# A change to a kernel

A Trainium2 kernel in raw Bass. Each change is traced through the code before it is run; then its result is given, and at the end why.

## The inputs

From the reference program:

~~~python
kernel_name = 'mk_vit_tower_cls_d2_tok_img1024_r4_d69e80'
~~~

The reference program's inputs, by name, type and shape:

~~~text
x: float32 [8, 512, 256, 4]
cls_tok: float32 [1, 1, 256]
L0_tok_weight: float32 [256, 4]
L0_tok_weighted_sum: float32 [256, 256]
L0_attn_sf_w: float32 [256, 256]
L0_attn_sf_b: float32 [256]
L0_attn_mask: float32 [256, 256]
L0_attn_wq: float32 [256, 256]
L0_attn_bq: float32 [256]
L0_attn_wk: float32 [256, 256]
L0_attn_bk: float32 [256]
L0_attn_wv: float32 [256, 256]
L0_attn_bv: float32 [256]
L0_attn_wo: float32 [256, 256]
L0_attn_bo: float32 [256]
L0_attn_ff1_w: float32 [1024, 256]
L0_attn_ff1_b: float32 [1024]
L0_attn_ff2_w: float32 [256, 1024]
L0_attn_ff2_b: float32 [256]
L0_attn_g1: float32 [256]
L0_attn_b1: float32 [256]
L0_attn_g2: float32 [256]
L0_attn_b2: float32 [256]
L0_attn_g3: float32 [256]
L0_attn_b3: float32 [256]
L0_ffn_w_gate: float32 [704, 256]
L0_ffn_w_up: float32 [704, 256]
L0_ffn_w_down: float32 [256, 704]
L1_attn_w_in: float32 [1024, 256]
L1_attn_b_in: float32 [1024]
L1_attn_w_conv: float32 [512, 1, 4]
L1_attn_b_conv: float32 [512]
L1_attn_w_xproj: float32 [32, 512]
L1_attn_w_dt: float32 [16, 512]
L1_attn_b_dt: float32 [16]
L1_attn_w_out: float32 [256, 512]
L1_ffn_W_qkv: float32 [256, 768]
L1_ffn_b_qkv: float32 [768]
L1_ffn_W_gate: float32 [256, 8]
L1_ffn_b_gate: float32 [8]
L1_ffn_W_experts: float32 [8, 256, 256]
L1_ffn_b_experts: float32 [8, 256]
~~~

## The kernel

This version passes the check below. Parts that the changes do not touch are left out, as marked.

~~~python
import concourse.bass as bass
from concourse import mybir
from contextlib import ExitStack
import numpy as np
FP32 = mybir.dt.float32
BF16 = mybir.dt.bfloat16
U32 = mybir.dt.uint32
ALU = mybir.AluOpType
ACT = mybir.ActivationFunctionType
AX = mybir.AxisListType.X
P = 128
B, S, D, DP1 = 8, 512, 256, 4
KD = D // P
NH, HD = 16, 16
# ... lines 15 to 18 left out
E = 8
TB = S // P
NT = 1 + B * TB
# ... lines 22 to 43 left out
def past(eng, sem, value):
    if not isinstance(value, int) or value > 0:
        eng.wait_ge(sem, value)
class Chain:
    def __init__(self, eng, sem, base=0):
        self.eng, self.sem, self.base, self.n = eng, sem, base, 0
    def did(self, ins):
        ins.then_inc(self.sem, 1)
        self.n += 1
    def wait(self):
        self.eng.wait_ge(self.sem, self.base + self.n)
    def link(self, ins):
        self.did(ins)
        self.wait()
class Area:
    def __init__(self, nc, name, owed=(), owes=None):
        self.nc, self.name, self.ctx, self.used, self.owed, self.owes = nc, name, ExitStack(), [], owed, owes
# ... lines 61 to 63 left out
    def sem(self, name):
        self.used.append(self.nc.alloc_semaphore(f"{self.name}_{name}"))
        return self.used[-1]
# ... lines 67 to 78 left out
def col(env, name, k=0):
# ... lines 80 to 83 left out
        self.region, self.sem, self.at, self.loads = region, sem, 0, []
# ... lines 85 to 114 left out
def pass_constants(nc, env, io):
    a = Area(nc, "const", owes=env.owed)
    with a.ctx:
        s_in = a.sem("in")
        s_zero = a.sem("zero")
# ... lines 120 to 140 left out
def pass_tokens(nc, env, io):
    a = Area(nc, "tok", owes=env.owed)
    KT = DP1 * KD
    ps = env.ps
    with a.ctx:
# ... lines 146 to 159 left out
        t1 = a.sb("t1", [P, 4])
        s_w, s_fold, s_bias, s_wr, s_bc = (a.sem(n) for n in ("w", "fold", "bias", "wr", "bc"))
# ... lines 162 to 294 left out
class Norm:
    def __init__(self, nc, env, a):
        self.nc, self.env = nc, env
# ... lines 298 to 305 left out
        nc, env = self.nc, self.env
# ... lines 307 to 313 left out
        nc, env = self.nc, self.env
# ... lines 315 to 318 left out
    def apply(self, dve, src, s, u, s_T):
# ... lines 320 to 322 left out
        self.nc.vector.tensor_scalar(self.z[:, u, :], src, self.mv[:, u, 0:1], self.rs[:, u:u + 1],
                                     ALU.subtract, ALU.mult).then_inc(self.s_z, 1)
QK_W = 4 * P
SLOTS = 6
RUNS = ((0, 3), (3, 2), (5, 1))
HG = 4
NG = NH // HG
HALF = NH // 2
# ... lines 331 to 334 left out
def load_stacks(sp, io, m, b, qs, ks, sem, runs=RUNS):
    for at, n in runs:
        rows = slice(0, 2 * HD * n, 2) if at == 0 else slice(2 * HD * (at - 3) + 1, 2 * HD * (at - 3 + n), 2)
# ... lines 338 to 341 left out
def pass_qkv(nc, env, io):
    a = Area(nc, "qkv", owes=env.owed)
    ps = env.ps
    with a.ctx:
# ... lines 346 to 352 left out
        rest = a.sb("rest", [P, 2, QK_W])
        parts = a.sb("parts", [P, 2, 2, SLOTS, P], BF16)
        ln = Norm(nc, env, a)
        s_rep, s_pb, s_bias, s_fold, s_kbd = (a.sem(n) for n in ("rep", "pb", "bias", "fold", "kbd"))
        s_T, s_zT, s_qk, s_v, s_qkf, s_p0, s_rest, s_p1, s_p2, s_va, s_c, s_cls = (
            a.sem(n) for n in ("T", "zT", "qk", "v", "qkf", "p0", "rest", "p1", "p2", "va", "c", "cls"))
        s_out, s_vout, s_cout = a.sems("out", 2), a.sems("vout", 2), a.sems("cout", 2)
        s_took = a.sem("took")
# ... lines 361 to 364 left out
        s_clsp, c_cls, s_v0p, c_v0, s_diag, s_zero = (a.sem(n) for n in ("clsp", "c_cls", "v0p", "c_v0", "diag", "zero"))
# ... lines 366 to 369 left out
        def _(sp):
# ... lines 371 to 374 left out
            def first_loads(s):
                if s == 8:
                    ahead.load_mask(sp, io)
                    sp.wait_ge(s_diag, 16 * 6)
                    sp.wait_ge(s_zero, 1)
# ... lines 380 to 392 left out
            def class_value_rows():
                sp.wait_ge(env.s_blank, 32)
                sp.wait_ge(s_v0p, 1)
                for c in range(3):
                    for half in range(2):
                        sp.dma_start(io["diag_parts"][c, 0:1, half, :].rearrange("b (h x) -> b h x", h=HALF)[:, :, 0:HD + 1],
                                     v0p[:, c, half * HALF * (HD + 1):(half + 1) * HALF * (HD + 1)]
                                     .rearrange("b (h d) -> b h d", d=HD + 1)).then_inc(s_diag, 16)
            for s, u, n in tiles():
                sp.wait_ge(s_p2, s + 1)
                sp.dma_start(io["qk_parts"][:, :, :, s, :].rearrange("m j p t -> p (m j) t"),
                             parts[:, u, :, :, :].rearrange("p m j t -> p (m j) t")).then_inc(s_out[u], 16)
# ... lines 405 to 420 left out
        def _(pe):
# ... lines 422 to 429 left out
            nc.tensor.matmul(ps[:, 6, 0:D], env.ones[0:1, 0:P], bv, start=False, stop=True).then_inc(s_pb, 1)
# ... lines 431 to 475 left out
        def _(act):
# ... lines 477 to 485 left out
            def take_qk(s, u, n):
# ... lines 487 to 501 left out
                nc.scalar.copy(part_of(parts, u, 0), by_block(qkf[:, u, :])).then_inc(s_p0, 1)
            def take_class(b):
# ... lines 504 to 507 left out
                nc.scalar.activation(cls_p[:, b % 2, 0, :], ps[0:NH, 6 + b % 2, :], ACT.Relu).then_inc(s_cls, 1)
# ... lines 509 to 517 left out
        def _(pool):
# ... lines 519 to 522 left out
            def class_value():
# ... lines 524 to 526 left out
                pool.sem_inc(s_took, 1)
                ch.link(nc.gpsimd.tensor_copy(v0p[:, 0, :], row))
                pool.sem_inc(s_took, 1)
                ch.link(nc.gpsimd.tensor_tensor(v0r[:, :], row, v0p[:, 0, :], ALU.subtract))
                pool.sem_inc(s_took, 1)
                ch.link(nc.gpsimd.tensor_copy(v0p[:, 1, :], v0r[:, :]))
                pool.sem_inc(s_took, 1)
                nc.gpsimd.tensor_tensor(v0p[:, 2, :], v0r[:, :], v0p[:, 1, :], ALU.subtract).then_inc(s_v0p, 1)
                pool.wait_ge(s_v0p, 1)
                pool.sem_inc(s_took, 1)
            nc.gpsimd.memset(ahead.vb[:, :, :], 0.0).then_inc(s_zero, 1)
# ... lines 538 to 546 left out
        def _(dve):
# ... lines 548 to 563 left out
            def split(s, u):
                dve.wait_ge(s_p0, s + 1)
                past(dve, s_p2, s - 1)
                nc.vector.tensor_tensor(by_block(rest[:, u, :]), by_block(qkf[:, u, :]), part_of(parts, u, 0), ALU.subtract).then_inc(s_rest, 1)
                dve.wait_ge(s_rest, s + 1)
                nc.vector.tensor_copy(part_of(parts, u, 1), by_block(rest[:, u, :])).then_inc(s_p1, 1)
# ... lines 570 to 577 left out
            def class_part(b, i):
# ... lines 579 to 584 left out
                if i == 0:
                    nc.vector.tensor_tensor(rest_c, whole, part[:, 0, :], ALU.subtract).then_inc(c_cls, 1)
                elif i == 1:
                    nc.vector.tensor_copy(part[:, 1, :], rest_c).then_inc(c_cls, 1)
                else:
                    nc.vector.tensor_tensor(part[:, 2, :], rest_c, part[:, 1, :], ALU.subtract).then_inc(s_clsp, 1)
# ... lines 591 to 620 left out
    def load_stacks(self, sp, io, b, runs=RUNS):
        load_stacks(sp, io, self.n, b, self.qs, self.ks, self.s_stacks, runs)
    def load_values(self, sp, io, b):
        at, f = self.n * HALF * (HD + 1), HALF * (HD + 1)
# ... lines 625 to 632 left out
        self.first = Half(self.area, 0, self.s_stacks[0], self.s_values[0])
        self.causal = self.area.sb("causal", [P, S])
        self.vb = self.area.sb("vb", [NH * SLOTS, 2, HALF * 2 * HD], BF16)
# ... lines 636 to 639 left out
        for at, n in runs:
# ... lines 641 to 647 left out
        for at, n in RUNS:
# ... lines 649 to 652 left out
def pass_causal(nc, env, io):
    a = Area(nc, "causal", owes=env.owed)
    ps = env.ps
    R = HD * SLOTS
    with a.ctx:
        ahead = env.causal
        halves = [ahead.first, Half(a, 1, ahead.s_stacks[1], ahead.s_values[1])]
        s_stacks, s_values, s_const, causal, vb = ahead.s_stacks, ahead.s_values, ahead.s_const, ahead.causal, ahead.vb
# ... lines 661 to 668 left out
        s_w, s_z0, s_prod, s_c8 = (a.sem(n) for n in ("w", "z0", "prod", "c8"))
# ... lines 670 to 672 left out
        STEPS = NG * TB
# ... lines 674 to 679 left out
        def _(sp):
            halves[1].load_stacks(sp, io, 0)
            halves[1].load_values(sp, io, 0)
            sp.dma_start(v0[:, :], io["v_all"][0, 0:B, :]).then_inc(s_w, 16)
            env.ahead["mlp"].start(sp)
            for b in range(1, B):
                if b >= 2:
                    sp.wait_ge(s_pv, STEPS * (b - 2) + TB * (NG - 1) + 1)
                ahead.load_class(sp, io, b)
                for half in range(2):
                    sp.wait_ge(s_sc[HG - 1], STEPS * (b - 1) + STEPS // 2 * (half + 1))
                    halves[half].load_stacks(sp, io, b)
                    sp.wait_ge(s_pv, STEPS * (b - 1) + STEPS // 2 * (half + 1))
# ... lines 693 to 778 left out
        def _(pool):
            pool.wait_ge(s_const, CONSTS)
            for b in range(0, B):
                for g in range(NG):
                    for kt in range(TB):
                        for j in (0, 2):
                            pool.wait_ge(s_relu[j], STEPS * b + TB * g + kt + 1)
# ... lines 786 to 788 left out
        def _(dve):
# ... lines 790 to 792 left out
            dve.sem_inc(s_prod, 1)
# ... lines 794 to 806 left out
            def divide(b, g):
# ... lines 808 to 815 left out
                nc.vector.tensor_tensor(o.rearrange("p t (j d) -> p t j d", d=HD), sums[:, :, :, 0:HD],
                                        den[:, 1, :, :].rearrange("p t (j a) -> p t j a", a=1)
                                        .to_broadcast([P, TB, HG, HD]), ALU.mult).then_inc(s_o, 1)
# ... lines 819 to 827 left out
            dve.wait_ge(s_w, 16)
# ... lines 829 to 839 left out
        self.ch, self.val, self.spacing = ch, val, spacing
# ... lines 841 to 843 left out
def round_blocks(nc, rows, done):
    for q in rows:
        q.ch.did(nc.vector.tensor_reduce(q.top, q.x_blocks, AX, ALU.max, apply_absolute_value=True))
# ... lines 847 to 867 left out
    for q, sem in zip(rows, done):
        q.ch.wait()
        nc.vector.tensor_tensor(q.val, q.val, q.spacing, ALU.subtract).then_inc(sem, 1)
# ... lines 871 to 876 left out
        self.ch, self.val, self.spacing, self.gap = ch, val, spacing, gap
# ... lines 878 to 883 left out
        q.ch.did(nc.vector.tensor_reduce(q.top, q.x_blocks, AX, ALU.max, apply_absolute_value=True))
# ... lines 885 to 893 left out
    for q, sem in zip(rows, masked):
        q.ch.wait()
        nc.vector.tensor_scalar(q.spacing.bitcast(U32), q.val.bitcast(U32), 0x7F800000, None, ALU.bitwise_and).then_inc(sem, 1)
def snap_blocks(dve, nc, rows, gaps, done):
    for q, (sem, value) in zip(rows, gaps):
        dve.wait_ge(sem, value)
        q.ch.did(nc.vector.scalar_tensor_tensor(q.val, q.gap, MAGIC, q.val, ALU.add, ALU.add))
    for q, sem in zip(rows, done):
        q.ch.wait()
        nc.vector.scalar_tensor_tensor(q.val, q.val, MAGIC, q.gap, ALU.subtract, ALU.subtract).then_inc(sem, 1)
NLINKS = 5
def pass_mlp(nc, env, io):
    a = Area(nc, "mlp", owes=env.owed)
    ps = env.ps
    KF = FF // P
    T_O, T_Z, X2, FA, FB, F2 = range(6)
    with a.ctx:
# ... lines 911 to 924 left out
        s_A, s_oT, s_xb, s_B, s_x2, s_C, s_zT, s_fa, s_fb, s_ra, s_rb, s_F2, s_hx, s_h, c_pool = (
# ... lines 926 to 931 left out
        def _(pe):
# ... lines 933 to 939 left out
            def turn_o(s, u):
# ... lines 941 to 944 left out
                last.then_inc(s_A, 1)
# ... lines 946 to 988 left out
        def _(act):
# ... lines 990 to 996 left out
            for s, u, n in tiles():
                act.wait_ge(s_A, s + 1)
# ... lines 999 to 1067 left out
def pass_fp4(nc, env, io):
    a = Area(nc, "fp4", owed=env.owed)
    ps = env.ps
    GW = I4 // 2
    T_Z, G0, U0, T_H, DN = 0, 1, 3, 5, 7
    with a.ctx:
# ... lines 1074 to 1082 left out
        minus = a.sb("minus", [P, 2])
# ... lines 1084 to 1098 left out
        s_rs, s_z, s_zm, s_hm, s_zg, s_hg, c_rs, s_minus, s_free = (
            a.sem(n) for n in ("rsd", "zn", "zm", "hm", "zg", "hg", "c_rsd", "minus", "free"))
        block = a.block()
        @block.sync
        def _(sp):
# ... lines 1104 to 1109 left out
            for i in range(3):
                sp.dma_start(runs[:, i * n:(i + 1) * n, :], zero.to_broadcast([P, n, BLANK * D])).then_inc(env.s_blank_z, 16)
# ... lines 1112 to 1163 left out
        def _(act):
# ... lines 1165 to 1184 left out
            def gaps_h(s, u):
                act.wait_ge(s_hm, s + 1)
                nc.scalar.activation(hgap[:, u, :], hsp[:, u, :], ACT.Relu, bias=minus[:, 0:1], scale=MAGIC).then_inc(s_hg, 1)
            def gaps_z(s, u):
                act.wait_ge(s_zm, s + 1)
                nc.scalar.activation(zgap[:, u, :], zsp[:, u, :], ACT.Relu, bias=minus[:, 0:1], scale=MAGIC).then_inc(s_zg, 1)
# ... lines 1191 to 1216 left out
        def _(pool):
            def blocks(v):
                return v.rearrange("p (n k) -> p n k", k=BLK)
            def statistics(s, u):
# ... lines 1221 to 1224 left out
                nc.gpsimd.tensor_tensor(nm[:, u:u + 1], ln.mv[:, u, 0:1], minus[:, 1:2], ALU.mult).then_inc(c_rs, 1)
# ... lines 1226 to 1250 left out
        def _(dve):
# ... lines 1252 to 1254 left out
            nc.vector.memset(minus[:, 1:2], -1.0).then_inc(s_minus, 1)
# ... lines 1256 to 1299 left out
def pass_ssm_in(nc, env, io):
    a = Area(nc, "ssm", owes=env.owed)
    ps = env.ps
    X0, Z16, T0, PR = 0, 4, 5, 7
    H = DC - 1
    with a.ctx:
# ... lines 1306 to 1466 left out
        def _(dve):
# ... lines 1468 to 1504 left out
            dve.sem_inc(s_xb0, 1)
# ... lines 1506 to 1523 left out
def pass_experts(nc, env, io):
    a = Area(nc, "moe", owed=env.owed)
    ps = env.ps
# ... lines 1527 to 1530 left out
    NZ, NW, NY, NV, NQ, NS = 10, 2, 10, 4, 3, 6
# ... lines 1532 to 1534 left out
    with a.ctx:
# ... lines 1536 to 1554 left out
        rest = a.sb("rest", [P, 2, QK_W])
        parts = a.sb("parts", [P, NQ, 2, SLOTS, P], BF16)
# ... lines 1557 to 1573 left out
        after = room.rearrange("p a t -> p (a t)")[0:1, 0:2 * NSLOT * E].rearrange("p (n j e) -> p n j e", n=2, e=E)
# ... lines 1575 to 1594 left out
        s_u, s_e, s_l, s_m, s_a, s_ys, s_y0, s_h0, s_mm, s_h, c_dve = (
            a.sem(n) for n in ("u", "e", "l", "m", "a", "ysc", "y0s", "h0", "mm", "h", "c_dve"))
# ... lines 1597 to 1599 left out
        s_T, s_zT, s_g, s_mx, s_ex, s_qk, s_v, s_p0, s_rest, s_p1, s_p2, s_va = (
            a.sem(n) for n in ("T", "zTs", "gs", "mx", "exs", "qk", "vs", "p0", "rests", "p1", "p2", "va"))
        s_lg, s_chosen, s_count, s_place, s_all, s_n, c_g, c_p, c_n = (
            a.sem(n) for n in ("lgs", "chosens", "count", "places", "all", "n", "c_g", "c_p", "c_n"))
        s_slots, s_dT, s_dz, s_dW, s_dM, s_y, s_fsc, s_fmx, s_ones = (
            a.sem(n) for n in ("slots", "dT", "dz", "dW", "dM", "ys", "fsc", "fmx", "ones"))
# ... lines 1606 to 1623 left out
        def _(sp):
# ... lines 1625 to 1630 left out
            def parts_out(s):
                u = (s - 1) % NQ
                sp.wait_ge(s_p2, s)
                sp.dma_start(io["qk_parts"][:, :, :, s, :].rearrange("m j p t -> p (m j) t"),
                             parts[:, u, :, :, :].rearrange("p m j t -> p (m j) t")).then_inc(s_out[u], 16)
# ... lines 1636 to 1672 left out
        def _(pe):
# ... lines 1674 to 1812 left out
            def first_scores(i):
                heads, unit, h, t = env.heads, i // MAXIMA, i // TB % HALF, i % TB
                if i == MAXIMA:
                    pe.wait_ge(heads.s_load[1], LOADED)
                if i == 0:
                    pe.wait_ge(heads.s_load[0], LOADED)
# ... lines 1819 to 1822 left out
                nc.tensor.matmul(ps[:, MB[i % len(MB)], :], heads.qs[0:HD * SLOTS, unit, h, t * P:(t + 1) * P],
                                 heads.ks[0:HD * SLOTS, unit, h, :], start=True, stop=True).then_inc(s_fsc, 1)
# ... lines 1825 to 1832 left out
        def _(act):
# ... lines 1834 to 1838 left out
            nc.scalar.activation(t[:, EX, :], t[:, ABS, :], ACT.Exp, scale=-1.0).then_inc(s_e, 1)
            act.wait_ge(s_e, 1)
# ... lines 1841 to 1866 left out
            def second_part(s):
                act.wait_ge(s_rest, s)
                nc.scalar.copy(part_of(parts, (s - 1) % NQ, 1), by_block(rest[:, s % 2, :])).then_inc(s_p1, 1)
# ... lines 1870 to 1887 left out
            act.wait_ge(s_mx, 1)
            nc.scalar.activation(ex[:, :, :], ex[:, :, :], ACT.Exp).then_inc(s_ex, 1)
            act.wait_ge(s_slots, 1)
            for j in range(NSLOT):
# ... lines 1892 to 1897 left out
                if j >= 4 and j % 4 == 0 and j // 4 - 1 < 2 * HEAD_PIECES:
                    unit, piece = 1 + (j // 4 - 1) // HEAD_PIECES, (j // 4 - 1) % HEAD_PIECES
# ... lines 1900 to 1905 left out
        def _(pool):
            nc.gpsimd.memset(no[:, :], 0.0)
            def deviation(p):
# ... lines 1909 to 1915 left out
                nc.gpsimd.tensor_tensor(nm[:, u, 0:w], no[:, :].to_broadcast([P, w]), nm[:, u, 0:w], ALU.subtract).then_inc(s_rs, 1)
# ... lines 1917 to 1952 left out
        def _(dve):
# ... lines 1954 to 1966 left out
            nc.vector.tensor_scalar(bias_q[:, :], env.cols[:, a0:a0 + KD], 0.25, None, ALU.mult).then_inc(s_n, 1)
            nc.vector.tensor_copy(tri[:, 0, :], pre.tri)
            nc.vector.tensor_scalar(tri[:, 1, :], pre.tri, -1.0, 1.0, ALU.mult, ALU.add)
            dve.wait_ge(s_n, 1)
# ... lines 1971 to 2081 left out
            def weigh():
                nc.vector.tensor_tensor(ex[:, :, :], top[:, :, :], top[:, :, 0:1].to_broadcast([P, NT, E]), ALU.subtract).then_inc(s_mx, 1)
# ... lines 2084 to 2089 left out
            def turned(j):
# ... lines 2091 to 2137 left out
MAXIMA = 4 * HALF
VW = HALF * (HD + 1)
LOADED = STACKS + 16
PARTS = [(at, n, key) for at, n in RUNS for key in range(2)]
HEAD_PIECES = len(PARTS) + 1
class Heads:
    def __init__(self, env, keep):
        rows = HD * SLOTS + 3
        self.qs = env.o.bitcast(BF16)[0:rows, 0:NT - 1, :].rearrange("p (a h) t -> p a h t", a=4)
        self.ks = env.x.bitcast(BF16)[0:rows, 0:NT - 1, :].rearrange("p (a h) t -> p a h t", a=4)
        early, at = env.early[1], 0
# ... lines 2149 to 2157 left out
        self.s_load, self.s_w = keep.sems("load", 4), keep.sem("heads_w")
    def load(self, sp, io, b, half, buf):
        load_stacks(sp, io, half, b, self.qs[:, buf, :, :], self.ks[:, buf, :, :], self.s_load[buf])
        sp.dma_start(self.v[:, buf, :, :], io["v_all"][bass.ds(1 + TB * b, TB), :, half * VW:(half + 1) * VW]
                     .rearrange("n p f -> p n f")).then_inc(self.s_load[buf], 16)
# ... lines 2163 to 2177 left out
    def load_class(self, sp, io):
        sp.dma_start(self.v0, io["v_all"][0, 0:B, :]).then_inc(self.s_w, 16)
        sp.dma_start(self.own, io["own"][0:HALF, 0:VW].rearrange("h (g d) -> h g d", d=HD + 1)).then_inc(self.s_w, 16)
class Slot:
    def __init__(self, s, i=None):
        self.s, self.i = s, i
    def has(self, k):
        return self.i is not None or 0 <= self.s - k < UNITS
    def follows(self):
        return self.i is not None or self.s >= 3
    def n(self, k):
        return self.s - k if self.i is None else 4 * self.i + (self.s - k)
    def b(self, k):
        return (self.s - k) // 2 if self.i is None else 2 * self.i + (self.s - k) // 2
    def half(self, k):
        return (self.s - k) % 2
    def buf(self, k):
        return (self.s - k) % 4
    def turn(self, k):
        return (self.s - k) // 4 if self.i is None else self.i + (self.s - k) // 4
def slots():
    for s in range(1, UNITS + 2):
        yield Slot(s)
def pass_attend(nc, env, io):
    a = Area(nc, "attend", owes=env.keep.used)
    ps = env.ps
    R = HD * SLOTS
# ... lines 2205 to 2210 stand in the diff
        heads = env.heads
        qs, ks, v, room, v0, own = heads.qs, heads.ks, heads.v, heads.room, heads.v0, heads.own
        s_load, s_w = heads.s_load, heads.s_w
        w = a.sb("w", [P, HG, 2, S])
        vbd = a.sb("vbd", [HALF, B, 2, HALF, HD + 1])
        vb = a.sb("vb", [CR, B, 2, HALF * 2 * HD], BF16)
        v0p = a.sb("v0p", [B, 3, 2 * VW], BF16)
        v0r = a.sb("v0r", [B, 2 * VW])
        prod = a.sb("prod", [P, KD, B])
        own_s = a.sb("own_s", [HALF, 2, B])
        mx = a.sb("mx", [P, TB, HALF])
        mm = a.sb("mm", [P, TB, HALF])
        side = a.sb("side", [P, TB, P])
        nparts = a.sb("nparts", [NR + HALF, 3, S], BF16)
        nrest = a.sb("nrest", [NR + HALF, S])
# ... lines 2226 to 2230 left out
        pT = a.sb("pT", [P, TB, P // HALF, HALF])
        t1 = a.sb("t1", [P, 2, HALF, HD + 1])
        oc = a.sb("oc", [1, HALF, HD])
        rc = a.sb("rc", [1, HALF])
        cls = a.sb("cls", [B, D])
# ... lines 2236 to 2241 stand in the diff
        s_msc, s_mx, s_nm, s_A, s_AT, s_np, s_D1, s_P, s_ps, s_B, s_PT, s_C, s_t2, s_D, s_oc, s_oo = (
            a.sem(n) for n in ("msc", "mxs", "nm", "A", "AT", "np", "D1", "P", "pss", "B", "PT", "C", "t2", "D",
                               "ocs", "oo"))
        s_sc, s_p = (a.sems(n, HG) for n in ("sc", "p"))
        land = env.early[0][:, 0:8 * D].rearrange("p (n d) -> p n d", n=8)
        s_land, s_e, s_e1 = a.sems("land", 8), a.sem("e"), a.sem("e1")
        s_pv, s_ctxs, s_t, s_n, s_o, c_max, c_cls, c_div, s_cw, s_took, s_zero, s_cls, s_out, c_parts = (
            a.sem(n) for n in ("pv", "ctxs", "t", "n", "os", "c_max", "c_cls", "c_div", "cws", "took", "zero",
# ... lines 2250 to 2255 stand in the diff
                sp.wait_ge(s_o, NG * b + NG)
                sp.sem_inc(s_took, 1)
                sp.dma_start(io["out"][bass.ds(b, 1), 1:S + 1, :].rearrange("a (t p) d -> p (a t) d", p=P),
# ... lines 2259 to 2264 stand in the diff
                sp.wait_ge(s_v0p, 1)
                for c in range(3):
# ... lines 2267 to 2288 stand in the diff
                    sp.wait_ge(s_np, x.n(1) + 1)
                    past(sp, s_pv, STEPS * (x.n(1) - 1))
                    sp.sem_inc(s_took, 1)
# ... lines 2292 to 2298 stand in the diff
                    heads.load(sp, io, x.b(-2), x.half(2), x.buf(2))
                if x.has(1):
                    sp.wait_ge(s_oc, x.n(1) + 1)
                    sp.sem_inc(s_took, 1)
# ... lines 2303 to 2313 left out
        def _(pe):
            pe.wait_ge(s_prod, 1)
            for half in range(2):
                for m in range(KD):
                    last = nc.tensor.matmul(ps[0:HALF, MISC, half * B:(half + 1) * B],
# ... lines 2319 to 2321 left out
            def max_scores(x, h, t):
# ... lines 2323 to 2325 left out
                done = MAXIMA * (x.n(0) - 2)
                past(pe, s_mx, done + i - RING + 1 if i >= RING else [done + n for n in (-1, 0, -2)][i])
# ... lines 2328 to 2330 left out
            def scores(x, k, j):
# ... lines 2332 to 2335 left out
                if i >= RING:
                    pe.wait_ge(s_p[(i - RING) % HG], STEPS * x.n(2) + (i - RING) // HG + 1)
                else:
                    past(pe, s_p[(2, 3, 1)[i]], STEPS * x.n(2))
                nc.tensor.matmul(ps[:, SC + i % RING, :], ks[:, x.buf(2), HG * g + j, kt * P:(kt + 1) * P],
                                 qs[:, x.buf(2), HG * g + j, :], start=True, stop=True).then_inc(s_sc[j], 1)
            def class_values(n, b, half, k):
# ... lines 2343 to 2349 stand in the diff
                    nc.tensor.matmul(ps[:, CTX, :], vb[:, b, half, 2 * HD * HG * g:2 * HD * HG * (g + 1)],
                                     cwp[:, half, :], start=True, stop=False, skip_group_check=True)
            def values(n, half, buf, k):
                g, kt = k // TB, k % TB
                for j in range(HG):
                    pe.wait_ge(s_p[j], STEPS * n + k + 1)
# ... lines 2356 to 2360 left out
            def turn(group, parity, before, count):
                pe.wait_ge(s_ctxs, group + 1)
                past(pe, before, count)
                for t in range(TB):
                    last = nc.tensor.transpose(ps[:, MISC, t * P:(t + 1) * P], ctx[:, parity, t * P:(t + 1) * P],
                                               env.ident[:, :])
                last.then_inc(s_t, 1)
# ... lines 2368 to 2374 stand in the diff
                        last = nc.tensor.transpose(ps[:, MISC, t * P:(t + 1) * P], side[:, t, :], env.ident[:, :])
                    last.then_inc(s_A, 1)
                if k == 2 and x.follows():
                    turn(2 * x.n(2) - 1, 1, *((s_AT, c + 1) if x.has(1) else (s_oc, UNITS)))
                if k == 4 and x.has(1):
                    pe.wait_ge(s_P, c + 1)
                    past(pe, s_n, 2 * x.n(2))
                    pe.sem_inc(s_took, 1)
                    for t in range(TB):
                        last = nc.tensor.transpose(ps[:, MISC, t * HALF:(t + 1) * HALF], pc[:, t * P:(t + 1) * P],
                                                   env.ident[0:HALF, 0:HALF])
                    last.then_inc(s_B, 1)
                if k == 5 and x.has(1):
                    pe.wait_ge(s_PT, c + 1)
                    pe.sem_inc(s_took, 1)
                    for t in range(TB):
                        last = nc.tensor.matmul(ps[:, MISC, 0:VW], pT[:, t, :, :].rearrange("p a h -> p (a h)"), v[:, x.buf(1), t, :],
                                                start=(t == 0), stop=(t == TB - 1))
# ... lines 2393 to 2406 stand in the diff
                        if j == (2 if k % TB == 1 else 1):
                            side_work(x, k)
                        if j == 3:
                            if k and x.has(2):
                                values(x.n(2), x.half(2), x.buf(2), k - 1)
                            if k == 0 and x.follows():
                                values(x.n(3), x.half(3), x.buf(3), STEPS - 1)
                        if x.s > 1 and x.has(0):
                            max_scores(x, k, j)
                        if x.has(2):
                            scores(x, k, j)
            end = Slot(UNITS - 1)
            values(end.n(0), end.half(0), end.buf(0), STEPS - 1)
            turn(2 * UNITS - 1, 1, s_n, 2 * UNITS - 1)
        @block.scalar
        def _(act):
            def take(group, parity):
                act.wait_ge(s_pv, TB * (group + 1))
                past(act, s_t, group - 1)
                nc.scalar.copy(ctx[:, parity, :], ps[:, CTX, :]).then_inc(s_ctxs, 1)
# ... lines 2427 to 2435 stand in the diff
                    past(act, s_cwp, c)
                    nc.scalar.activation(cw[:, :], turned[0:CR, :], ACT.Exp)
                    nc.scalar.activation(cwp[:, u, :], turned[0:CR, :], ACT.Exp).then_inc(s_cw, 1)
                if k == 3 and x.has(1):
                    act.wait_ge(s_D1, c + 1)
                    past(act, s_B, c)
                    past(act, s_t2, c)
                    nc.scalar.activation(m1[:, 3:4], own_s[:, u, bass.ds(x.b(1), 1)], ACT.Exp, bias=m1[:, 2:3])\
                        .then_inc(s_ps, 1)
                    nc.scalar.activation(pc[:, :], turned[KR:KR + HALF, :], ACT.Exp, bias=m1[:, 2:3]).then_inc(s_P, 1)
# ... lines 2446 to 2448 left out
            for x in slots():
                c, u = x.n(1), x.half(1)
                for k in range(STEPS):
                    kt = k % TB
                    if x.has(2):
                        q = STEPS * x.n(2) + k
# ... lines 2455 to 2474 left out
        def _(pool):
            def add(group, parity, b, g):
                pool.wait_ge(s_n, group + 1)
                pool.wait_ge(s_e, TB * (b + 1))
                pool.sem_inc(s_took, 1)
# ... lines 2480 to 2482 left out
            def parts(x):
                c = x.n(1)
                ch = Chain(pool, c_parts, 3 * c)
                pool.wait_ge(s_AT, c + 1)
                if x.i is not None or c >= 1:
                    pool.wait_ge(s_nmd[1 - x.half(1)], 48 * (x.b(2) + 1))
                past(pool, s_o, 2 * x.n(2) - 1)
                pool.sem_inc(s_took, 1)
                minus = turned[SPLIT, :]
                rest, p = nrest[SPLIT, :], [nparts[SPLIT, i, :] for i in range(3)]
                ch.link(nc.gpsimd.tensor_copy(p[0], minus))
                ch.link(nc.gpsimd.tensor_tensor(rest, minus, p[0], ALU.subtract))
                pool.sem_inc(s_took, 1)
                ch.link(nc.gpsimd.tensor_copy(p[1], rest))
                nc.gpsimd.tensor_tensor(p[2], rest, p[1], ALU.subtract).then_inc(s_np, 1)
                pool.wait_ge(s_np, c + 1)
                pool.sem_inc(s_took, 1)
            def class_weights(x):
                c, u = x.n(1), x.half(1)
                ch = Chain(pool, c_cw, 3 * c)
                pool.wait_ge(s_cw, c + 1)
                pool.sem_inc(s_took, 1)
                ch.link(nc.gpsimd.tensor_tensor(cw[:, :], cw[:, :], cwp[:, u, :], ALU.subtract))
                pool.sem_inc(s_took, 1)
                ch.link(nc.gpsimd.tensor_copy(cwp[32:64, u, :], cw[32:64, :]))
                pool.sem_inc(s_took, 1)
                ch.link(nc.gpsimd.tensor_copy(cw1[64:CR, :], cw[64:CR, :]))
                pool.sem_inc(s_took, 1)
                nc.gpsimd.tensor_tensor(cwp[64:CR, u, :], cw[64:CR, :], cw1[64:CR, :], ALU.subtract).then_inc(s_cwp, 1)
                pool.wait_ge(s_cwp, c + 1)
                pool.sem_inc(s_took, 1)
            ORDER = list(range(1, NT)) + [0]
            def fetch(i):
                s = ORDER[i]
                past(pool, s_e, i - 3)
                for j in range(2):
                    at = 2 * (i % 4) + j
                    nc.gpsimd.indirect_dma_start(land[:, at, :], None, io["sorted"],
                                                 bass.IndirectOffsetOnAxis(ap=env.pos[:, s, j:j + 1], axis=0))\
                        .then_inc(s_land[at], 16)
            def combine(i):
                s, at = ORDER[i], 2 * (i % 4)
                ch = Chain(pool, s_e1, 2 * i)
                for j in range(2):
                    pool.wait_ge(s_land[at + j], 16 * (i // 4 + 1))
                pool.sem_inc(s_took, 1)
                ch.link(nc.gpsimd.tensor_tensor(land[:, at:at + 2, :], land[:, at:at + 2, :],
                                                env.gates[:, s, :].rearrange("p (j a) -> p j a", a=1).to_broadcast([P, 2, D]),
                                                ALU.mult))
                pool.sem_inc(s_took, 1)
                ch.link(nc.gpsimd.tensor_tensor(env.h[:, s, :], env.h[:, s, :], land[:, at, :], ALU.add))
                pool.sem_inc(s_took, 1)
                nc.gpsimd.tensor_tensor(env.h[:, s, :], env.h[:, s, :], land[:, at + 1, :], ALU.add).then_inc(s_e, 1)
            ch = Chain(pool, c_v0)
            pool.wait_ge(s_w, 32)
            pool.sem_inc(s_took, 1)
            ch.link(nc.gpsimd.tensor_copy(v0p[:, 0, :], v0))
            pool.sem_inc(s_took, 1)
            ch.link(nc.gpsimd.tensor_tensor(v0r[:, :], v0, v0p[:, 0, :], ALU.subtract))
            pool.sem_inc(s_took, 1)
            ch.link(nc.gpsimd.tensor_copy(v0p[:, 1, :], v0r[:, :]))
            pool.sem_inc(s_took, 1)
# ... lines 2545 to 2600 stand in the diff
                dve.wait_ge(s_AT, c + 1)
                past(dve, s_P, c)
                nc.vector.tensor_reduce(m1[:, 2:3], wide[KR:KR + HALF, :], AX, ALU.max, negate=True).then_inc(s_D1, 1)
            def class_own(x):
                c, u = x.n(1), x.half(1)
                ch = Chain(dve, c_cls, CL * c)
                dve.wait_ge(s_C, c + 1)
                dve.wait_ge(s_ps, c + 1)
                past(dve, s_D, c)
# ... lines 2610 to 2616 stand in the diff
                c = x.n(1)
                ch = Chain(dve, c_cls, CL * c + 1)
                dve.wait_ge(s_D, c + 1)
                past(dve, s_oo, 16 * c)
                row = ps[0:1, MISC, 0:VW].rearrange("p (h d) -> p h d", d=HD + 1)
                ch.link(nc.vector.reciprocal(rc[:, :], row[:, :, HD:HD + 1].rearrange("p h a -> p (h a)")))
                nc.vector.tensor_tensor(oc[:, :, :], row[:, :, 0:HD],
                                        rc[:, :].rearrange("p (h a) -> p h a", a=1).to_broadcast([1, HALF, HD]),
                                        ALU.mult).then_inc(s_oc, 1)
            def divide(group, parity):
                dve.wait_ge(s_t, group + 1)
                past(dve, s_o, group - 1)
                sums = ps[:, MISC, :].rearrange("p (t j d) -> p t j d", j=HG, d=2 * HD)
                nc.vector.reciprocal(den[:, :, :], sums[:, :, :, HD:HD + 1].rearrange("p t j d -> p t (j d)")).then_inc(c_div, 1)
                dve.wait_ge(c_div, group + 1)
# ... lines 2632 to 2658 stand in the diff
            hs = env.h[:, 1 + TB * (B - 1):NT, HG * HD * (NG - 1):D]
            nc.vector.tensor_tensor(hs, hs, o[:, 1, :, :], ALU.add).then_inc(s_o, 1)
            dve.wait_ge(s_clsin, 16)
            dve.wait_ge(s_e, NT)
# ... lines 2663 to 2666 left out
def build(nc, io):
    keep = Area(nc, "keep")
    with keep.ctx:
        env = Lasting()
        env.keep, env.owed = keep, []
        env.h = keep.sb("h", [P, NT, D])
        env.x = keep.sb("x", [P, NT, D])
        env.o = keep.sb("o", [P, NT, D])
        env.ident = keep.sb("ident", [P, P])
        env.cols = keep.sb("cols", [P, NCOLS])
        env.ones = keep.sb("ones", [P, P])
        env.mhalf = keep.sb("mhalf", [P, 1])
        env.eps = keep.sb("eps", [P, 1])
        env.qk0 = keep.sb("qk0", [P, 4, B])
        env.kbd = keep.sb("kbd", [P, KD, NH])
        env.head_mask = keep.sb("head_mask", [P, KD, NH])
        env.gap = keep.sb("gap", [P, 1])
        env.ps = keep.ctx.enter_context(nc.psum_tensor("ps", [P, 8, 512], FP32))
        env.gap_pool = keep.sb("gap_pool", [P, 1])
        env.first_mx = keep.sb("first_mx", [P, 2, TB, HALF])
# ... lines 2687 to 2690 left out
        env.take_wait_dve, env.take_wait_pool = take_wait_dve, take_wait_pool
        env.early = [keep.sb("early0", [P, 6400]), keep.sb("early1", [P, 5400])]
        env.ahead = {}
# ... lines 2694 to 2711 left out
        at = w.at
# ... lines 2713 to 2717 left out
        at = w.at
        env.pos = env.early[0][:, at:at + 2 * NT].bitcast(U32).rearrange("p (s j) -> p s j", j=2)
        env.gates = env.early[0][:, at + 2 * NT:at + 4 * NT].rearrange("p (s j) -> p s j", j=2)
        env.heads = Heads(env, keep)
        env.cs = env.early[1][:, env.heads.end:env.heads.end + (NT - 1) * GC].rearrange("p (n c) -> p n c", c=GC)
        env.s_blank, env.s_blank_z, env.s_last, env.s_late = (
            keep.sem(n) for n in ("blank", "blank_z", "last", "late"))
        env.planes = env.x.rearrange("p n d -> p (n d)")[:, BLANK * D:BLANK * D + 5 * SEQ].rearrange("p (n t) -> p n t", n=5)
# ... lines 2726 to 2796 left out
    arrays, io = {}, {}
# ... lines 2798 to 2800 left out
        io[name] = nc.dram_tensor(f"in_{name}", a.shape, _mybir.dt.from_np(a.dtype), kind="ExternalInput").ap()
# ... lines 2802 to 2806 left out
def scratch(nc, io):
# ... lines 2808 to 2811 left out
    io["diag"] = nc.dram_tensor("diag", (B, 2, HALF * (HALF + 1) * (HD + 1)), FP32, kind="Internal").ap()
# ... lines 2813 to 2815 left out
~~~

## The check

Each version is built for the chip and then run in the instruction-level simulator with its race detector on. The run must end, and the outputs must be finite and agree with the reference within bounds. A version can fail by a data race, a semaphore race, a deadlock, NaN or inf, wrong values, a read of memory that it has not written, or a refusal by the build. The simulator fills memory that was never written with NaN and refuses most reads of bytes that still belong to an earlier tile. The race detector takes semaphore waits and drains, with what follows from them, as order. Queue order serves between TensorE's matmuls and transposes, except in the row-tile case below; on another engine it does not order a compute instruction's write after an earlier compute instruction's read, whatever the distance. It also counts as data races, when nothing orders them, two engines on one PSUM bank and 32-partition quadrant, reads included; two matmuls from different row tiles of one tiling mode into one bank and quadrant; and two Pool instructions in which different Q7 cores both read or both write the same 16 partitions, the cores being counted from each operand's start partition. A wait on an engine's compute instruction covers its earlier compute instructions. Most reads of SBUF or PSUM bytes last written under another tensor's name are refused, padding included.

## Change 1, to the kernel above

~~~diff
--- before.py
+++ after.py
@@ -2205,6 +2205,7 @@
     CR, KR, NR = 72, 96, 104
     SPLIT = slice(KR, NR + HALF)
     GROUPS = ((0, 3), (32, 2), (64, 1))
+    COPIES, PART = KR // HALF, HALF // 2
     RING = 3
     SC, MX, CTX, MISC = 0, RING, 2 * RING, 2 * RING + 1
     with a.ctx:
@@ -2236,6 +2237,7 @@
         ctx, turned, wide = room[:, 0:2, :], room[:, 2, :], heads.wide
         den = a.sb("den", [P, TB, HG])
         o = a.sb("o", [P, 2, TB, HG * HD])
+        s_vbd, s_dparts = a.sem("vbds"), a.sem("dparts")
         s_prod, s_self, s_vb, s_diag, s_clsin, s_v0p, c_v0, s_cwp, c_cw = (
             a.sem(n) for n in ("prods", "self", "vbs", "diag", "clsin", "v0ps", "c_v0", "cwps", "c_cw"))
         s_nmd, s_owns = a.sems("nmd", 2), a.sem("owns")
@@ -2250,6 +2252,8 @@
                                "cls", "out", "c_parts"))
         block = a.block()
         STEPS = 2 * TB
+        def lumps(unit):
+            return min(unit, 2) + 2 * max(unit - 2, 0)
         @block.sync
         def _(sp):
             def store(b):
@@ -2259,6 +2263,7 @@
                              env.h[:, bass.ds(1 + TB * b, TB), :]).then_inc(s_out, 16)
             def class_rows():
                 sp.wait_ge(env.s_blank, 32)
+                sp.wait_ge(s_w, 32)
                 for half in range(2):
                     sp.dma_start(io["diag"][:, half, :].rearrange("b (h x) -> b h x", h=HALF)[:, :, 0:HD + 1],
                                  v0[:, half * VW:(half + 1) * VW].rearrange("b (h d) -> b h d", d=HD + 1)).then_inc(s_diag, 16)
@@ -2267,22 +2272,22 @@
                     for half in range(2):
                         sp.dma_start(io["diag_parts"][c, :, half, :].rearrange("b (h x) -> b h x", h=HALF)[:, :, 0:HD + 1],
                                      v0p[:, c, half * VW:(half + 1) * VW].rearrange("b (h d) -> b h d", d=HD + 1))\
-                            .then_inc(s_diag, 16)
+                            .then_inc(s_dparts, 16)
             def class_tables():
-                sp.wait_ge(s_diag, 128)
+                sp.wait_ge(s_diag, 32)
+                sp.dma_start(vbd[:, :, :, :, :].rearrange("h b a g d -> h (b a) (g d)"),
+                             io["diag"][:, :, 0:HALF * VW].rearrange("b a (h x) -> h (b a) x", h=HALF)).then_inc(s_vbd, 16)
+                sp.wait_ge(s_dparts, 96)
                 sp.wait_ge(s_zero, 1)
                 for at, n in GROUPS:
                     for c in range(n):
                         sp.dma_start(vb[at + HALF * c:at + HALF * (c + 1), :, :, :].rearrange("h b a x -> h (b a) x"),
                                      io["diag_parts"][c, :, :, 0:HALF * HALF * 2 * HD]
                                      .rearrange("b a (h x) -> h (b a) x", h=HALF)).then_inc(s_vb, 16)
-                sp.dma_start(vbd[:, :, :, :, :].rearrange("h b a g d -> h (b a) (g d)"),
-                             io["diag"][:, :, 0:HALF * VW].rearrange("b a (h x) -> h (b a) x", h=HALF)).then_inc(s_vb, 16)
-            sp.wait_ge(s_w, 32)
             sp.wait_ge(env.s_last, 16 * LAST_BLOCKS)
             sp.wait_ge(env.s_late, 16 * LATE_BLOCKS)
             class_rows()
-            heads.load(sp, io, 1, 1, 3)
+            class_tables()
             for x in slots():
                 if x.has(1):
                     u = x.half(1)
@@ -2292,7 +2297,7 @@
                     for c in range(3):
                         sp.dma_start(qs[R + c:R + c + 1, x.buf(1), :, :], nparts[NR:NR + HALF, c, :]).then_inc(s_nmd[u], 16)
                     if x.s == 1:
-                        class_tables()
+                        heads.load(sp, io, 1, 1, 3)
                 if x.has(2) and (x.i is not None or x.s + 2 < UNITS):
                     sp.wait_ge(s_pv, STEPS * (x.n(2) + 1))
                     sp.sem_inc(s_took, 1)
@@ -2343,7 +2348,7 @@
                 g, kt = k // TB, k % TB
                 if kt == 0:
                     if n == 0 and g == 0:
-                        pe.wait_ge(s_vb, 112)
+                        pe.wait_ge(s_vb, 96)
                     if g == 0:
                         pe.wait_ge(s_cwp, n + 1)
                     past(pe, s_ctxs, 2 * n + g)
@@ -2368,7 +2373,7 @@
             def side_work(x, k):
                 c = x.n(1)
                 if k == 1 and x.has(1):
-                    pe.wait_ge(s_nm, c + 1)
+                    pe.wait_ge(s_nm, lumps(c + 1))
                     past(pe, s_oc, c)
                     past(pe, s_n, 2 * x.n(2) - 1)
                     for t in range(TB):
@@ -2393,14 +2398,18 @@
                     last.then_inc(s_C, 1)
                 if k == 6 and x.has(2):
                     turn(2 * x.n(2), 0, *((s_t2, c + 1) if x.has(1) else (s_n, 2 * x.n(2))))
-                if k == 7 and x.has(1):
-                    pe.wait_ge(s_t2, c + 1)
-                    past(pe, s_n, 2 * x.n(2) + 1)
-                    pe.sem_inc(s_took, 1)
-                    nc.tensor.matmul(ps[:, MISC, 0:VW], env.ones[:, :], t1[:, 1, :, :].rearrange("h g d -> h (g d)"),
-                                     start=True, stop=True).then_inc(s_D, 1)
+                if k == 7 and x.s > 1 and x.has(1):
+                    class_sum(c)
+            def class_sum(c):
+                pe.wait_ge(s_t2, c + 1)
+                past(pe, s_n, 2 * c - 1)
+                pe.sem_inc(s_took, 1)
+                nc.tensor.matmul(ps[:, MISC, 0:VW], env.ones[:, :], t1[:, 1, :, :].rearrange("h g d -> h (g d)"),
+                                 start=True, stop=True).then_inc(s_D, 1)
             for x in slots():
                 for k in range(STEPS):
+                    if x.s == 2 and k == 1:
+                        class_sum(0)
                     for j in range(HG):
                         if j == 1 and k and x.has(2):
                             class_values(x.n(2), x.b(2), x.half(2), k - 1)
@@ -2427,9 +2436,11 @@
             def class_work(x, k):
                 c, u = x.n(1), x.half(1)
                 if k == 1 and x.has(1):
-                    act.wait_ge(s_A, c + 1)
                     past(act, s_D1, c)
                     nc.scalar.copy(wide[KR:KR + HALF, S:S + 1], own_s[:, u, bass.ds(x.b(1), 1)])
+                    act.wait_ge(s_A, c + 1)
+                    past(act, s_np, c)
+                    past(act, s_cw, c)
                     nc.scalar.copy(turned, ps[:, MISC, :]).then_inc(s_AT, 1)
                 if k == 2 and x.has(1):
                     act.wait_ge(s_AT, c + 1)
@@ -2545,56 +2556,66 @@
             nc.gpsimd.tensor_tensor(v0p[:, 2, :], v0r[:, :], v0p[:, 1, :], ALU.subtract).then_inc(s_v0p, 1)
             pool.wait_ge(s_v0p, 1)
             pool.sem_inc(s_took, 1)
+            nc.gpsimd.memset(vb[:, :, :, :].rearrange("r b a x -> r (b a x)").bitcast(FP32), 0.0).then_inc(s_zero, 1)
+            pool.wait_ge(s_zero, 1)
+            pool.sem_inc(s_took, 1)
             pool.wait_ge(env.s_last, 16 * LAST_BLOCKS)
             pool.wait_ge(env.s_late, 16 * LATE_BLOCKS)
             for x in slots():
                 if x.has(1):
-                    parts(x)
-                    if x.s == 1:
-                        nc.gpsimd.memset(vb[:, :, :, :], 0.0).then_inc(s_zero, 1)
-                        pool.wait_ge(s_zero, 1)
-                        pool.sem_inc(s_took, 1)
+                    if x.s > 1:
+                        parts(x)
                     class_weights(x)
-                owed = [i for i in ((0, 1, 2, 3) if x.s == 1 else (2 * x.s, 2 * x.s + 1)) if i < NT]
-                for i in owed:
-                    fetch(i)
+                for i in (0, 1, 2, 3) if x.s == 1 else (2 * x.s, 2 * x.s + 1):
+                    if i < NT:
+                        fetch(i)
                 if x.follows():
                     add(2 * x.n(2) - 1, 1, x.b(3), 2 * x.half(3) + 1)
-                for i in owed:
+                for i in (2 * x.s - 2, 2 * x.s - 1):
+                    if i >= NT:
+                        continue
                     if x.follows():
                         pool.wait_ge(s_o, 2 * x.n(2))
                     past(pool, s_e, i)
                     pool.sem_inc(s_took, 1)
                     combine(i)
-                pool.wait_ge(s_e, min(2 * x.s + 2, NT))
+                pool.wait_ge(s_e, min(2 * x.s, NT))
                 pool.sem_inc(s_took, 1)
                 if x.has(2):
                     add(2 * x.n(2), 0, x.b(2), 2 * x.half(2))
         @block.vector
         def _(dve):
-            nc.vector.memset(side[:, :, :], 0.0)
-            nc.vector.memset(t1[:, 1, :, :], 0.0)
-            nc.vector.memset(pT[:, :, :, :], 0.0)
             nc.vector.tensor_tensor(prod[:, :, :], env.qk0[:, 0:2, :], env.qk0[:, 2:4, :], ALU.mult).then_inc(s_prod, 1)
+            nc.vector.memset(side[:, :, NR + HALF:P], 0.0)
             dve.wait_ge(s_self, 1)
             nc.vector.tensor_copy(own_s[:, :, :].rearrange("h a b -> h (a b)"), ps[0:HALF, MISC, 0:2 * B]).then_inc(s_owns, 1)
-            def largest(x, mx):
+            def largest(x, mx, first, n):
                 unit = x.n(0)
-                past(dve, s_mx, MAXIMA * (unit - 1))
+                past(dve, s_mx, MAXIMA * (unit - 2) + (first + n) * TB)
                 past(dve, s_A, unit)
                 rows = bass.ds(TB * x.b(0), TB)
-                at = E + x.half(0) * HALF
+                heads = slice(first, first + n)
+                at = E + x.half(0) * HALF + first
                 env.take_wait_dve()
-                nc.vector.tensor_tensor(mm[:, :, :], mx[:, :, :], env.cs[:, rows, at:at + HALF], ALU.max).then_inc(c_max, 1)
-                dve.wait_ge(c_max, unit + 1)
+                nc.vector.tensor_tensor(mm[:, :, heads], mx[:, :, heads], env.cs[:, rows, at:at + n], ALU.max).then_inc(c_max, 1)
+                dve.wait_ge(c_max, lumps(unit) + (1 if first else 0) + 1)
                 env.take_wait_dve()
-                for r, n in GROUPS:
-                    nc.vector.tensor_tensor(
-                        side[:, :, r:r + HALF * n].rearrange("p t (a h) -> p t a h", a=n),
-                        env.cs[:, rows, at:at + HALF].rearrange("p t (a h) -> p t a h", a=1).to_broadcast([P, TB, n, HALF]),
-                        mm[:, :, :].rearrange("p t (a h) -> p t a h", a=1).to_broadcast([P, TB, n, HALF]), ALU.subtract)
-                nc.vector.tensor_scalar(side[:, :, NR:NR + HALF], mm[:, :, :], -1.0, None, ALU.mult)
-                nc.vector.tensor_copy(side[:, :, KR:KR + HALF], env.cs[:, rows, NH + at:NH + at + HALF]).then_inc(s_nm, 1)
+                nc.vector.tensor_tensor(
+                    side[:, :, 0:KR].rearrange("p t (a h) -> p t a h", h=HALF)[:, :, :, heads],
+                    env.cs[:, rows, at:at + n].rearrange("p t (a h) -> p t a h", a=1).to_broadcast([P, TB, COPIES, n]),
+                    mm[:, :, heads].rearrange("p t (a h) -> p t a h", a=1).to_broadcast([P, TB, COPIES, n]), ALU.subtract)
+                nc.vector.tensor_scalar(side[:, :, NR + first:NR + first + n], mm[:, :, heads], -1.0, None, ALU.mult)
+                nc.vector.tensor_copy(side[:, :, KR + first:KR + first + n], env.cs[:, rows, NH + at:NH + at + n])\
+                    .then_inc(s_nm, 1)
+            def first_parts():
+                dve.wait_ge(s_AT, 1)
+                minus, rest = turned[SPLIT, :], nrest[SPLIT, :]
+                p = [nparts[SPLIT, i, :] for i in range(3)]
+                ch = Chain(dve, c_parts)
+                ch.link(nc.vector.tensor_copy(p[0], minus))
+                ch.link(nc.vector.tensor_tensor(rest, minus, p[0], ALU.subtract))
+                ch.link(nc.vector.tensor_copy(p[1], rest))
+                nc.vector.tensor_tensor(p[2], rest, p[1], ALU.subtract).then_inc(s_np, 1)
             CL = 1 + 1
             def class_max(x):
                 c = x.n(1)
@@ -2610,7 +2631,7 @@
                 ch.link(nc.vector.tensor_tensor(t1[0:HALF, 0, :, :], ps[0:HALF, MISC, 0:VW].rearrange("p (h d) -> p h d", d=HD + 1),
                                                 own[:, :, :], ALU.mult))
                 if c == 0:
-                    dve.wait_ge(s_vb, 112)
+                    dve.wait_ge(s_vbd, 16)
                 nc.vector.scalar_tensor_tensor(t1[0:HALF, 1, :, :], vbd[:, x.b(1), u, :, :], m1[:, 3:4], t1[0:HALF, 0, :, :],
                                                ALU.mult, ALU.add).then_inc(s_t2, 1)
             def class_divide(x):
@@ -2632,27 +2653,35 @@
                 nc.vector.tensor_tensor(o[:, parity, :, :].rearrange("p t (j d) -> p t j d", d=HD), sums[:, :, :, 0:HD],
                                         den[:, :, :].rearrange("p t (j a) -> p t j a", a=1)
                                         .to_broadcast([P, TB, HG, HD]), ALU.mult).then_inc(s_n, 1)
-            largest(Slot(0), env.first_mx[:, 0, :, :])
+            largest(Slot(0), env.first_mx[:, 0, :, :], 0, HALF)
+            nc.vector.memset(t1[:, 1, :, :], 0.0)
+            nc.vector.memset(pT[:, :, :, :], 0.0)
             for x in slots():
                 for k in range(STEPS):
+                    if x.s == 2 and k == 0:
+                        class_divide(Slot(1))
                     for t in range(TB):
                         if t == 1 and k == 2 and x.has(1):
                             class_max(x)
+                            if x.s == 1:
+                                first_parts()
                         if t == 1 and k == 3 and x.follows():
                             divide(2 * x.n(2) - 1, 1)
                         if t == 3 and k == 5 and x.has(1):
                             class_own(x)
                         if t == 3 and k == 6 and x.has(2):
                             divide(2 * x.n(2), 0)
-                        if t == 3 and k == 7 and x.has(1):
+                        if t == 3 and k == 7 and x.s > 1 and x.has(1):
                             class_divide(x)
                         at = TB * k + t
                         if x.s > 1 and x.has(0):
                             dve.wait_ge(s_msc, MAXIMA * (x.n(0) - 2) + TB * k + t + 1)
                             nc.vector.tensor_reduce(mx[:, t, k:k + 1], ps[:, MX + (at + 1) % RING, :], AX, ALU.max)\
                                 .then_inc(s_mx, 1)
-                if x.has(0):
-                    largest(x, mx if x.s > 1 else env.first_mx[:, 1, :, :])
+                    if x.s > 1 and x.has(0) and k in (PART, STEPS - 1):
+                        largest(x, mx, k // (STEPS - 1) * PART, PART)
+                if x.s == 1:
+                    largest(x, env.first_mx[:, 1, :, :], 0, HALF)
             divide(2 * UNITS - 1, 1)
             dve.wait_ge(s_n, 2 * UNITS)
             dve.wait_ge(s_o, 2 * UNITS - 1)
~~~

### Trace

1. The diff, hunk by hunk.
- COPIES = 96//8 = 12 and PART = 4 are added.
- Semaphores s_vbd and s_dparts are added.
- `lumps(unit)` is added.
- SP: the s_w wait moves into class_rows. The diag_parts stores count on s_dparts, vbd loads early on s_vbd, class_tables comes before the slot loop, and heads.load(1,1,3) moves into slot 1.
- PE: s_vb falls to 96 and s_nm becomes lumps(c+1). `class_sum` is pulled out; unit 0's call moves to slot 2, k == 1.
- ACT: the s_A wait comes after the wide copy, with added waits on s_np and s_cw before `turned` is written.
- Pool: the vb memset moves earlier and goes through an FP32 bitcast, unit 0's parts go to DVE, and combines lag fetches.
- DVE: side, t1 and pT memsets change, largest is split in two, first_parts is added, and unit 0's class_divide moves to slot 2, k == 0.

2. DMA counts. class_rows issues 2 diag stores (32) and 6 diag_parts stores (96). The waits are s_diag 32, s_dparts 96. vb gets 3+2+1 = 6 loads, so 96; PE waits 96. vbd gets one load, 16; DVE waits 16. Each wait is for the full total on its semaphore, which is the value at which the Trainium skill's DMA page lets data count as landed. v0 is read by the diag store after `sp.wait_ge(s_w, 32)`. The vb loads follow `sp.wait_ge(s_zero, 1)`, which the Pool memset increments without needing anything from class_tables. No cycle here.

3. vb bitcast. The last dim is 8*2*16 = 256 bf16 elements, contiguous after the rearrange, so the FP32 count is whole; zero bits are the same in either dtype.

4. Does the side buffer keep an unwritten column? Columns 0:96 come from the 12-copy subtract, 96:104 from the cs copy, 104:112 from the -1 multiply, 112:128 from the memset. All 128 are covered. Rows 24:32 and 48:64 now hold cs - mm rather than 0. That is at most 0, so the Exp stays at or below 1, and vb is zero in those rows. Values hold.

5. lumps. lumps(0)=0, lumps(1)=1, lumps(2)=2, lumps(3)=4, lumps(16)=30. DVE c_max waits: unit 0 → 1, unit 1 → 2, unit 2 → 3 then 4, unit 3 → 5 then 6. PE waits on s_nm 1, 2, 4. These match the increments. The lump calls come at k = 4 (4//7*4 = 0) and k = 7 (first = 4). The s_mx wait for unit 2 is 0 + 4*4 = 16 with 20 reductions issued, then 32 with 32 issued. `past(dve, s_A, unit)` in slot s needs s_A = s, which PE gives in slot s at k = 1. It covers the old reads of mm and side.

6. t1 and pT memsets. t1[:,1] is rewritten in class_own after a `ch.link`, whose wait covers the earlier memset. s_D1 comes from class_max, after the memset of pT; ACT waits s_D1 before s_P, PE waits s_P before s_B. The pT writer is in left-out lines; if it follows s_B it is ordered.

7. first_parts. DVE waits s_AT 1, links c_parts 1 to 3, then s_np 1. Pool's parts for c = 1 use base 3 after s_AT 2, and ACT writes that only after `past(act, s_np, c)` with c = 1. So the two engines' increments of c_parts and s_np are ordered.

8. Pool combines. Slot 1 fetches 0..3 and combines 0, 1, then waits s_e 2. Slot 2 fetches 4, 5 (waits s_e 1, 2), combines 2, 3, and waits s_e 4; add(0) needs s_e 4. Slot 4 reaches 8, and b = 1 needs 8. Slot 17 combines 32, the last of NT = 33. Sound.

9. Unit 0's class sum and divide. In slot 1 at k = 7 neither engine runs them now (`x.s > 1`). DVE program at slot 2, k = 0: `class_divide(Slot(1))` comes before the t loop. Slot(1).n(1) = 0, so it issues `dve.wait_ge(s_D, c + 1)`, s_D >= 1. Who increments s_D? Only class_sum in the printed lines, and for unit 0 that call stands at PE slot 2 under `x.s == 2 and k == 1`, after all of k = 0.

10. Can PE leave k = 0 of slot 2? x.has(0) holds and x.s > 1, so max_scores(x, 0, j) runs for j = 0..3. `done = MAXIMA * (x.n(0) - 2)` = 32*0 = 0. For i = 0, 1, 2 the list gives -1, 0, -2, so no wait is issued. For the fourth, `done + i - RING + 1` = 0 + 3 - 3 + 1 = 1, so PE waits s_mx >= 1.
 The line defining i is left out, but two things fix it as TB*h + t. DVE reads bank `MX + (at + 1) % RING` with at = TB*k + t. The list (-1, 0, -2) matches the previous unit's tail: at = 30 in bank 1, 31 in bank 2, 29 in bank 0. With three banks, the fourth score lands in the first score's bank and must await its reduction.

11. Who gives s_mx its first increment? The `tensor_reduce` in DVE's t loop under `x.s > 1 and x.has(0)`, first at slot 2, k = 0, t = 0. Slot 1 has none, as unit 1 uses env.first_mx. That reduction stands behind class_divide on the DVE queue, blocked on s_D >= 1. PE's class_sum(0) stands behind the s_mx >= 1 wait at k = 0, j = 3. Each stream stops at its wait; neither can pass it. The cycle is DVE waits s_D ← PE class_sum(0) ← PE wait s_mx 1 ← DVE reduce ← DVE wait s_D. PE's 64-deep queue does not help: per the Trainium skill's TensorE page only LDWEIGHTS is pulled ahead, and matmuls keep program order.

12. Does slot 1 itself reach this point? DVE does class_max at k = 2, first_parts, class_own at k = 5 (s_C, s_ps, s_vbd), then largest(1) waiting s_A 1. PE gives s_A, s_B and s_C in slot 1 with waits on s_nm 1, s_P and s_PT. Nothing there waits on s_oc or s_D, since c = 0 makes those pasts empty. `past(act, s_D1, 0)`, s_np 0 and s_cw 0 are empty too. So slot 1 completes, and slot 2 is reached.

13. Weighing. Counts, coverage and handover of semaphores close. The moved class_divide and class_sum form a cycle that depends on no timing, met at the start of slot 2 on every schedule. No race or bad value was found ahead of it. The forecast is a hang with DVE on s_D and PE on s_mx.

Verdict before the run: it deadlocks (chance of passing: 4 in 100).

### Result

The version deadlocked.

~~~text
DeadlockException: Deadlock detected!
simulate(): machine quiescent with 25 timeline(s) still parked — deadlock:
  core 0 I-25032: parked on SemWait { wait: SyncWait { sync_type: semaphore, id: 125, ant_name: Some("attend_ocs"), wait_mode: sem_ge_imm, wait_value: Some(1), wait_reg: None }, receive_overhead_ns: 0 }
  core 0 I-25338: parked on SemWait { wait: SyncWait { sync_type: semaphore, id: 144, ant_name: Some("attend_mxs"), wait_mode: sem_ge_imm, wait_value: Some(1), wait_reg: None }, receive_overhead_ns: 29 }
  core 0 I-28953: parked on SemWait { wait: SyncWait { sync_type: semaphore, id: 130, ant_name: Some("attend_sc3"), wait_mode: sem_ge_imm, wait_value: Some(1), wait_reg: None }, receive_overhead_ns: 8 }
  core 0 I-30546: parked on SemWait { wait: SyncWait { sync_type: semaphore, id: 115, ant_name: Some("attend_AT"), wait_mode: sem_ge_imm, wait_value: Some(2), wait_reg: None }, receive_overhead_ns: 8 }
[cut]
~~~

## Trying a fix

Steps 9 to 11 found it: `attend_mxs` at 1 is PE's wait, and `attend_ocs` at 1 awaits the blocked `class_divide(Slot(1))`. The printed part is cut before `s_D`. DVE's divide must follow k = 0's reductions; moving it there keeps PE's placement.

~~~diff
--- before.py
+++ after.py
@@ -2659,5 +2659,5 @@
             for x in slots():
                 for k in range(STEPS):
-                    if x.s == 2 and k == 0:
+                    if x.s == 2 and k == 1:
                         class_divide(Slot(1))
                     for t in range(TB):
~~~

DVE now raises `s_mx` to 4 before it waits on `s_D`, so PE passes its wait for 1 and reaches `class_sum(0)`. PE then needs only 2 and 3 before `side_work` waits on `s_oc`, which the divide supplies. No count or space changes. The risk is a hidden fault in later slots or in the early `vb` memset, which now precedes the `env.s_last` wait; it is moderate. Chance of passing: 83 in 100.

The patched version failed with a data race.

~~~text
RaceCondition: Serialization hazard (Pool instruction with Q7 core 6 reading SBUF partitions 96-111 then Pool instruction with Q7 core 0 reading SBUF partitions 96-111): the earlier instruction completes at semaphore $178 >= 16 and engine Pool has only waited for $178 >= 0 when the current instruction issues; two Q7 cores both reading, or both writing, the same 16 SBUF partitions at the same time can corrupt data and hang the Pool engine (seen on trn2 hardware). Make the Pool engine wait for the earlier instruction's completion before it issues the current one.
Earlier instruction:
[cut]
~~~

### A second try, on top of the first

The first fault is gone; the run shows a second one that it hid. The message is cut before it names the instructions, but core 6 on partitions 96-111 fits a full-height read, and completion at 16 fits `fetch`, whose `indirect_dma_start` reads `env.pos` and adds 16 to `s_land[at]`. Core 0 on 96-111 fits `parts`, reading `turned[SPLIT, :]` from partition 96. Slot 1 fetches 0 to 3, yet the change's lagged loop, `for i in (2 * x.s - 2, 2 * x.s - 1)`, combines only 0 and 1. Slot 2 therefore calls `parts` before any wait on the semaphores of fetches 2 and 3, and later slots repeat this. Pool must await those two fetches before `parts`, which also covers `class_weights` with its starts at 32 and 64. The combines can keep their lag.

~~~diff
--- before.py
+++ after.py
@@ -2565,4 +2565,7 @@
                 if x.has(1):
                     if x.s > 1:
+                        for i in (2 * x.s - 2, 2 * x.s - 1):
+                            for j in range(2):
+                                pool.wait_ge(s_land[2 * (i % 4) + j], 16 * (i // 4 + 1))
                         parts(x)
                     class_weights(x)
~~~

At the top of slot s only fetches 2s-2 and 2s-1 are outstanding, and the new waits use the counts that `combine` uses. `parts` last runs in slot 16, so i stays at 31, already fetched in slot 15. The waits rest on issued DMAs alone, so they add no cycle, and `parts` follows with its own `sem_inc`. A further hidden race, perhaps around the early `vb` memset or the left-out lines, is the remaining risk. Chance of passing: 83 in 100.

The patched version passed the check.

The pass confirms both moves together; the patched version was not run on a chip. It cures both faults, but gives up the overlap of two fetches with `parts`. `class_sum(0)` before PE's fourth max score would also have broken the cycle. Hence "DVE's divide must follow k = 0's reductions" is too strong: with PE's placement kept, only the first reduction must precede it. The identity of the two Pool reads remains inferred, and that `parts` last runs in slot 16 rests on `UNITS`, a left-out line.

## Why change 1 failed

Two engines deadlock when each waits for the other ahead of the work that the other needs; at least one of them must issue that work before its own wait. In the earlier passing kernel, PE's class-sum matmul (then inline in `side_work`) and DVE's class_divide for unit 0 both stood at k = 7 of slot 1, before any max score waited for a slot 2 reduction. This rule comes from the code's wait graph and each engine's program order. The TensorE page has matmuls keep program order, so a chip would hang too (not run).

The second fault has its own rule: an indirect DMA issued by Pool is a Pool instruction whose cores read the offsets, and a later one that starts at another partition can hand the same partitions to another core; it is a hazard where both read or both write them. Queue order does not separate the two; a wait on the first one's semaphore, or one that follows from its completion, does. Before the change each slot combined all that it had fetched, so the `s_land` waits in `combine` stood ahead of the next slot's `parts`.

The trace in hindsight. The forecast was right and by the true cause; steps 9 to 11 decided it.

Step 12 is false in "Nothing there waits on s_oc or s_D": SP waits in slot 1 on `sp.wait_ge(s_oc, x.n(1) + 1)`, that is 1. PE still reaches slot 2, so the verdict stands.

Step 8's "Sound" is false as well. It counted `s_e` and the combines, but did not ask which fetches are still in flight when the next slot's `parts` reads from partition 96. The first run could not show this, because Pool still waited for s_AT to reach 2 in front of that read.

Step 10 inferred i from a left-out line, and the value on which PE was parked supports it. Step 6 left the pT writer open; the patched version passed with that memset as the change has it.

To carry over. When a wait and the work that feeds it are moved on two engines' queues to different points of a shared loop, check what each engine must still get from the other between those points, starting with the first trip, where a ring of PSUM banks first needs its readers. When consumers are made to lag behind their fetches, check also which other instructions the consumers' waits used to protect.
